# A change to a kernel

A Trainium2 kernel in Tile for eight cores. Each change is traced through the code before it is run; then its result is given, and at the end why.

## The inputs

From the reference program:

~~~python
kernel_name = 'mk_decoder_postln_d1_seqx_r8_2f1f39'
~~~

The reference program's inputs, by name, type and shape, before any split over the cores:

~~~text
x: bfloat16 [16, 64, 512]
ctx_4096: bfloat16 [16, 64, 512]
L0_attn_w_gate: bfloat16 [1376, 512]
L0_attn_w_up: bfloat16 [1376, 512]
L0_attn_w_down: bfloat16 [512, 1376]
L0_xattn_Wq: bfloat16 [512, 512]
L0_xattn_bq: bfloat16 [512]
L0_xattn_Wk: bfloat16 [512, 512]
L0_xattn_bk: bfloat16 [512]
L0_xattn_Wv: bfloat16 [512, 512]
L0_xattn_bv: bfloat16 [512]
L0_xattn_interference: bfloat16 [16, 4, 4]
L0_xattn_amp: bfloat16 [1]
L0_xattn_Wo: bfloat16 [512, 512]
L0_xattn_bo: bfloat16 [512]
L0_ffn_W_base: bfloat16 [512, 512]
L0_ffn_b_base: bfloat16 [512]
L0_ffn_W_router: bfloat16 [8, 512]
L0_ffn_lora_A: bfloat16 [8, 16, 512]
L0_ffn_lora_B: bfloat16 [8, 512, 16]
~~~

## The kernel

This version passes the check below.

~~~python
from concourse import mybir
Alu = mybir.AluOpType
Act = mybir.ActivationFunctionType
AX = mybir.AxisListType
bf = mybir.dt.bfloat16
f16 = mybir.dt.float16
f32 = mybir.dt.float32
u16 = mybir.dt.uint16
i32 = mybir.dt.int32
E = mybir.EngineType
CORES = ("core_a", "core_b", "hbm")
I = 1376
IP = 1408
EPS = 1e-5
MISS = 6
FLAG = 127.5
X = "L0_xattn_"
F = "L0_ffn_"
def input_shard_spec():
    return {"x": (CORES, None, None), "ctx_4096": (CORES, None, None)}
def kernel(tc, ins, outs):
    with (
        tc.sbuf_pool(name="sb", bufs=1) as sb,
        tc.psum_pool(name="ps", bufs=1) as ps,
        tc.manual_schedule(),
    ):
        body(tc, tc.nc, ins, outs, sb, ps)
def body(tc, nc, ins, outs, sb, ps):
    V, S, P, T = nc.vector, nc.scalar, nc.gpsimd, nc.tensor
    x = ins["x"].rearrange("b s h -> (b s) h")
    ctx = ins["ctx_4096"].rearrange("b s h -> (b s) h")
    wg, wu, wd = ins["L0_attn_w_gate"], ins["L0_attn_w_up"], ins["L0_attn_w_down"]
    out = outs[0].rearrange("b s h -> (b s) h")
    BUFS = dict(sc=3, uu=2, yy=2, tp=1)
    def bank(tag, name):
        return ps.tile([128, 512], f32, name=name, tag=tag, bufs=BUFS[tag])
    def bank16(tag, name):
        return ps.tile([128, 1024], bf, name=name, tag=tag, bufs=BUFS[tag])
    def t_load(name, src, shape, q=None):
        t = sb.tile(shape, bf, name=name)
        (q or nc.sync).dma_start(out=t[:], in_=src, transpose=True)
        return t
    def const(name, shape, dtype, value, eng=None):
        t = sb.tile(shape, dtype, name=name)
        (eng or V).memset(t[:], value)
        return t
    def keep_warm(tile, n, rhs=None, lhs=None):
        lhs = ones[:, 0:128] if lhs is None else lhs
        for _ in range(n):
            T.matmul(tile[:], lhs, ones[:] if rhs is None else rhs, start=True, stop=True, skip_group_check=True)
    def transpose4(src, tp, chunks=(0, 1, 2, 3)):
        for c in chunks:
            T.transpose(tp[:, 128 * c:128 * (c + 1)], src[:, 128 * c:128 * (c + 1)], ident[:])
    blocks = ((0, 512), (512, 1024), (1024, I))
    inter = sb.tile([64, 4], bf, name="inter")
    nc.sync.dma_start(out=inter[:], in_=ins[X + "interference"].rearrange("h i j -> (h i) j"))
    wgT = [t_load(f"wgT{i}", wg[a:b, :], [128, 4, b - a]) for i, (a, b) in enumerate(blocks)]
    xn = sb.tile([128, 512], bf, name="xn")
    S.dma_start(out=xn[:], in_=x)
    inter16 = sb.tile([16, 16], bf, name="inter16")
    S.dma_start(out=inter16[:], in_=ins[X + "interference"].rearrange("h i j -> h (i j)"))
    amp = sb.tile([1, 1], bf, name="amp")
    P.dma_start(out=amp[:], in_=ins[X + "amp"][:].unsqueeze(0))
    scr = const("scr", [128, 8], f32, 0.0)
    ones = const("ones", [128, 512], bf, 1.0)
    S.activation(scr[:, 0:1], scr[:, 1:2], Act.Silu)
    bias = const("bias", [128, 4, 512], bf, 0.0)
    rk = const("rk", [128, 512], bf, 0.0)
    cn = sb.tile([128, 512], bf, name="cn")
    wr = sb.tile([8, 512], bf, name="wr")
    wuA = t_load("wuA", wu[0:1024, :], [128, 4, 1024])
    wuB = t_load("wuB", wu[1024:I, :], [128, 4, I - 1024])
    wkT = t_load("wkT", ins[X + "Wk"][:, :], [128, 4, 512])
    wdT = [sb.tile([128, n, 512], bf, name=f"wdT{i}") for i, n in enumerate((4, 6, 1))]
    nc.sync.dma_start(out=wdT[0][:], in_=wd[:, 0:512], transpose=True)
    nc.sync.dma_start(out=wdT[1][:], in_=wd[:, 512:1280], transpose=True)
    nc.sync.dma_start(out=wdT[2][:, 0, :], in_=wd[:, I - 128:I], transpose=True)
    wdc = [wdT[0][:, c, :] for c in range(4)] + [wdT[1][:, c, :] for c in range(6)] + [wdT[2][:, 0, :]]
    wvT = t_load("wvT", ins[X + "Wv"][:, :], [128, 4, 512])
    wqT = t_load("wqT", ins[X + "Wq"][:, :], [128, 4, 512])
    aT = t_load("aT", ins[F + "lora_A"].rearrange("e r d -> (e r) d"), [128, 4, 128])
    woT = t_load("woT", ins[X + "Wo"][:, :], [128, 4, 512])
    wbT = t_load("wbT", ins[F + "W_base"][:, :], [128, 4, 512])
    lb = sb.tile([128, 4, 8, 16], bf, name="lb")
    for c in range(4):
        nc.sync.dma_start(out=lb[:, c], in_=ins[F + "lora_B"][:, 128 * c:128 * (c + 1), :].rearrange("e p r -> p e r"))
    ident = const("ident", [128, 128], bf, 0.0, P)
    P.affine_select(ident[:], ident[:], pattern=[[-1, 128]], compare_op=Alu.not_equal, fill=1.0, base=0, channel_multiplier=1)
    P.dma_start(out=cn[:], in_=ctx)
    selh = const("selh", [16, 512], bf, 0.0, P)
    P.affine_select(
        selh[:].rearrange("p (c d) -> p c d", c=16), selh[:].rearrange("p (c d) -> p c d", c=16),
        pattern=[[-1, 16], [0, 32]], compare_op=Alu.not_equal, fill=1.0, base=0, channel_multiplier=1)
    sel = const("sel", [64, 512], bf, 0.0, P)
    P.affine_select(
        sel[:].rearrange("p (c d i) -> p c d i", c=16, d=8), sel[:].rearrange("p (c d i) -> p c d i", c=16, d=8),
        pattern=[[-4, 16], [0, 8], [-1, 4]], compare_op=Alu.not_equal, fill=1.0, base=0, channel_multiplier=1)
    mhalf = const("mhalf", [128, 1], f32, -0.5, P)
    for i, n in enumerate(("bk", "bq", "bv", "bo")):
        P.dma_start(out=bias[0:1, i, :], in_=ins[X + n][:].unsqueeze(0))
    P.dma_start(out=rk[0:1, :], in_=ins[F + "b_base"][:].unsqueeze(0))
    P.dma_start(out=wr[:], in_=ins[F + "W_router"][:, :])
    mask4 = sb.tile([128, 4], f32, name="mask4")
    V.tensor_reduce(mask4[:], ident[:].rearrange("p (g j) -> p j g", j=4), axis=AX.X, op=Alu.add)
    bdm = sb.tile([128, 32], f32, name="bdm")
    V.tensor_reduce(bdm[:], ident[:].rearrange("p (g j) -> p g j", j=4), axis=AX.X, op=Alu.add)
    bdmx = sb.tile([128, 32, 4], bf, name="bdmx")
    V.tensor_copy(bdmx[:], bdm[:].unsqueeze(2).to_broadcast([128, 32, 4]))
    bdr = sb.tile([128, 4], f32, name="bdr")
    V.tensor_reduce(bdr[:], ident[:].rearrange("p (r j) -> p r j", r=4), axis=AX.X, op=Alu.add)
    eye4 = const("eye4", [128, 4, 4], f32, 0.0)
    for j in range(4):
        V.memset(eye4[:, j, j:j + 1], 1.0)
    gains = sb.tile([128, 5], f32, name="gains")
    for i, gain in enumerate((1.0, 0.8, 0.65, 0.5, 0.4)):
        V.memset(gains[:, i:i + 1], gain / 590.0)
    ya1, yb1 = bank("yy", "ya1"), bank("yy", "yb1")
    y1 = ya1
    keep_warm(y1, 4)
    xtp = bank16("tp", "xtp")
    transpose4(xn, xtp)
    xT = sb.tile([128, 4, 128], bf, name="xT")
    V.tensor_copy(xT[:].rearrange("p c t -> p (c t)"), xtp[:, 0:512])
    keep_warm(y1, 3)
    s16 = sb.tile([128, I], f16, name="s16")
    ab = sb.tile([128, I], f16, name="ab")
    cmp = sb.tile([128, I], f16, name="cmp")
    ones16 = const("ones16", [128, 128], f16, 1.0)
    junk = sb.tile([128, 512], f16, name="junk")
    sums = sb.tile([128, 1], f32, name="sums")
    def gate(i):
        a, b = blocks[i]
        hp = bank("sc", f"h{i}")
        for k in range(4):
            T.matmul(hp[:, 0:b - a], xT[:, k, :], wgT[i][:, k, :], start=(k == 0), stop=(k == 3))
        S.activation(s16[:, a:b], hp[:, 0:b - a], Act.Silu)
    def keys(i):
        a, b = blocks[i]
        V.tensor_scalar(ab[:, a:b].bitcast(u16), s16[:, a:b].bitcast(u16), 0x7FFF, None, op0=Alu.bitwise_and)
    n_sc = [0]
    def sc1(name):
        n_sc[0] += 1
        return sb.tile([128, 1], f32, name=f"{name}{n_sc[0]}")
    cmps = []
    def step(t, n, kt):
        c = sc1("c")
        cm = sb.tile([128, I], f16, name=f"cmp{n_sc[0]}")
        V.tensor_scalar(cm[:, 0:n], ab[:, 0:n], t[:], -float(n // 2), op0=Alu.is_gt, op1=Alu.add, accum_out=c[:])
        t2 = sc1("t")
        V.scalar_tensor_tensor(t2[:], c[:], kt, t[:], op0=Alu.mult, op1=Alu.add)
        cmps.append(cm)
        return t2
    su = sb.tile([128, I], bf, name="su")
    ub = sb.tile([128, I], bf, name="ub")
    def up(i):
        a, b = blocks[i]
        u = bank("sc", f"u{i}")
        for k in range(4):
            rhs = wuA[:, k, a:b] if i < 2 else wuB[:, k, :]
            T.matmul(u[:, 0:b - a], xT[:, k, :], rhs, start=(k == 0), stop=(k == 3))
        S.copy(ub[:, a:b], u[:, 0:b - a])
        P.tensor_tensor(su[:, a:b], s16[:, a:b], ub[:, a:b], op=Alu.mult)
    gate(0)
    apr = bank("uu", "apr")
    for c in range(4):
        T.matmul(apr[:, 32 + 16 * c:48 + 16 * c], selh[:, 128 * c:128 * (c + 1)], inter16[:], start=True, stop=True)
    for c in range(4):
        T.matmul(apr[:, 4 * c:4 * c + 4], sel[:, 128 * c:128 * (c + 1)], inter[:], start=True, stop=True)
    T.matmul(apr[:, 16:17], ones[0:1, 0:128], amp[:], start=True, stop=True)
    keep_warm(y1, 2)
    S.activation(junk[:], s16[:, 0:512], Act.Abs, accum_out=sums[:])
    asb = sb.tile([128, 1], f32, name="asb")
    V.tensor_scalar(asb[:], apr[:, 16:17], 0.1, None, op0=Alu.mult)
    rv = sb.tile([128, 4, 4], f32, name="rv")
    V.scalar_tensor_tensor(rv[:], apr[:, 0:16].rearrange("p (c m) -> p c m", c=4), asb[:],
                           mask4[:].unsqueeze(1).to_broadcast([128, 4, 4]), op0=Alu.mult, op1=Alu.add)
    ra = sb.tile([128, 4, 4, 4], f32, name="ra")
    V.scalar_tensor_tensor(ra[:], apr[:, 32:96].rearrange("p (c j m) -> p c j m", c=4, j=4), asb[:],
                           eye4[:].unsqueeze(1).to_broadcast([128, 4, 4, 4]), op0=Alu.mult, op1=Alu.add)
    tt = sb.tile([128, 4, 4, 4], bf, name="tt")
    for m in range(4):
        V.tensor_tensor(tt[:, m], ra[:, :, :, m], rv[:, :, m].unsqueeze(2).to_broadcast([128, 4, 4]), op=Alu.mult)
    sm = sb.tile([128, 4, 4, 128], bf, name="sm")
    for m in range(4):
        P.tensor_tensor(sm[:, m].rearrange("p c (g j) -> p c g j", j=4),
                        bdmx[:].unsqueeze(1).to_broadcast([128, 4, 32, 4]),
                        tt[:, m].unsqueeze(2).to_broadcast([128, 4, 32, 4]), op=Alu.mult)
    keys(0)
    t = sc1("t")
    V.tensor_scalar(t[:], sums[:], 0.75 / 512, None, op0=Alu.mult)
    kt0 = sb.tile([128, 1], f32, name="kt0")
    V.tensor_scalar(kt0[:, 0:1], sums[:], 0.75 / 512 / 220.0, None, op0=Alu.mult)
    t = step(t, 512, kt0[:, 0:1])
    t = step(t, 512, kt0[:, 0:1])
    gate(1)
    keys(1)
    keep_warm(y1, 2)
    gate(2)
    kt4 = sb.tile([128, 5], f32, name="kt4")
    V.tensor_scalar(kt4[:], gains[:], t[:], None, op0=Alu.mult)
    keys(2)
    keep_warm(y1, 3)
    g = sb.tile([128, IP], bf, name="g")
    V.memset(g[:, 1280:1312], 0.0)
    R = sb.tile([128, 4, 128], bf, name="R")
    P.tensor_tensor(R[:].rearrange("p c (g j) -> p c g j", j=4), bdmx[:].unsqueeze(1).to_broadcast([128, 4, 32, 4]),
                    rv[:].unsqueeze(2).to_broadcast([128, 4, 32, 4]), op=Alu.mult)
    keep_warm(y1, 3)
    ctp = bank16("tp", "ctp")
    transpose4(cn, ctp)
    ctxT = sb.tile([128, 4, 128], bf, name="ctxT")
    S.copy(ctxT[:].rearrange("p c t -> p (c t)"), ctp[:, 0:512])
    keep_warm(y1, 4)
    wrTp = bank16("tp", "wrTp")
    for c in range(4):
        T.transpose(wrTp[:, 8 * c:8 * c + 8], wr[:, 128 * c:128 * (c + 1)], ident[0:8, 0:8])
    bqp = bank("uu", "bqp")
    for c in range(4):
        T.matmul(bqp[:, c:c + 1], bias[0:1, 1, 128 * c:128 * (c + 1)], ones[0:1, 0:1], start=True, stop=True)
    bq = sb.tile([128, 4], f32, name="bq")
    S.copy(bq[:], bqp[:, 0:4])
    wrT = sb.tile([128, 4, 8], bf, name="wrT")
    S.copy(wrT[:].rearrange("p c e -> p (c e)"), wrTp[:, 0:32])
    t = step(t, I, kt4[:, 0:1])
    t = step(t, I, kt4[:, 1:2])
    up(0)
    up(1)
    t = step(t, I, kt4[:, 2:3])
    up(2)
    t = step(t, I, kt4[:, 3:4])
    t = step(t, I, kt4[:, 4:5])
    su_ok = sb.tile([128, 1], f32, name="su_ok")
    vbd = [const(f"vbd{b}", [128, 16, 2, 2, 9], bf, 0.0, P) for b in range(2)]
    for b in range(2):
        P.memset(vbd[b][0:64, :, :, 0, 8:9], 1.0)
        P.memset(vbd[b][64:128, :, :, 1, 8:9], 1.0)
    msm = const("msm", [128, 128], bf, 0.0, P)
    mss = const("mss", [128, 128], bf, 0.0, P)
    rw = const("rw", [128, 512], bf, 0.0, P)
    k4 = [sb.tile([128, 2, 4, 64], bf, name=f"k4{c}") for c in range(4)]
    kpre = sb.tile([128, 4, 128], bf, name="kpre")
    vT = sb.tile([128, 4, 2, 64], bf, name="vT")
    def ctx_proj(i, w, dst, name):
        tile = bank("uu", name)
        for c in range(4):
            T.matmul(tile[:, 128 * c:128 * (c + 1)], bias[:, i, 128 * c:128 * (c + 1)], ones[:, 0:128], start=True, stop=False)
            for k in range(4):
                T.matmul(tile[:, 128 * c:128 * (c + 1)], w[:, k, 128 * c:128 * (c + 1)], ctxT[:, k, :], start=False, stop=(k == 3))
        return lambda: S.copy(dst, tile[:])
    def k4_chunk(c):
        tile = bank("sc", f"k4p{c}")
        for m in range(4):
            T.matmul(tile[:, 128 * m:128 * (m + 1)], sm[:, m, c, :], kpre[:, c, :], start=True, stop=True)
        S.copy(k4[c][:].rearrange("p b m k -> p m b k"), tile[:].rearrange("p (m b k) -> p m b k", m=4, b=2))
    def v_mix(b, eng, tag):
        tile = bank(tag, f"vp{b}")
        for c in range(4):
            for j in range(2):
                T.matmul(tile[64 * j:64 * j + 64, 128 * c:128 * (c + 1)], vT[:, c, b, :], R[:, c, :], start=True, stop=True)
        for j in range(2):
            pj = slice(64 * j, 64 * (j + 1))
            src = tile[pj, :].rearrange("p (h d n j) -> p h n j d", h=16, d=8, n=2, j=2)[:, :, :, j, :]
            eng(vbd[b][pj, :, :, j, 0:8], src)
    halves = (slice(0, 256), slice(256, 512))
    def down(tg, key, op, t, ya, yb, meanwhile=lambda i: None):
        for y, cols in zip((ya, yb), halves):
            T.matmul(y[:, 0:256], ident[:], xn[:, cols], start=True, stop=False, skip_group_check=True)
        for a, b, o in ((0, 512, 0), (512, 1024, 512), (1024, 1280, 1024), (1280, I, 1312)):
            V.scalar_tensor_tensor(g[:, o:o + b - a], key[:, a:b], t[:], su[:, a:b], op0=op, op1=Alu.mult)
        gT = [sb.tile([128, 4, 128], bf, name=f"gT{q}{tg}") for q in range(3)]
        def g_trans(q):
            lo, hi = 4 * q, min(4 * q + 4, 11)
            tp = bank16("sc", f"gtp{q}{tg}")
            for c in range(lo, hi):
                T.transpose(tp[:, 128 * (c - lo):128 * (c - lo + 1)], g[:, 128 * c:128 * (c + 1)], ident[:])
            S.copy(gT[q][:, 0:hi - lo, :].rearrange("p c t -> p (c t)"), tp[:, 0:128 * (hi - lo)])
        def part(lo, hi, y, cols):
            for c in range(lo, hi):
                T.matmul(y[:, 0:256], gT[c // 4][:, c % 4, :], wdc[c][:, cols], start=False, stop=(c == 10), skip_group_check=True)
        g_trans(0)
        g_trans(1)
        S.activation(scr[:, 2:3], scr[:, 1:2], Act.Exp)
        part(0, 4, ya, halves[0])
        part(0, 4, yb, halves[1])
        g_trans(2)
        meanwhile(0)
        part(4, 10, ya, halves[0])
        part(4, 10, yb, halves[1])
        part(10, 11, ya, halves[0])
        part(10, 11, yb, halves[1])
    def stats(ya, yb, name, eps):
        st = sb.tile([128, 2, 6], f32, name=f"st{name}")
        V.bn_stats(st[:, 0], ya[:, 0:256])
        V.bn_stats(st[:, 1], yb[:, 0:256])
        mv = sb.tile([128, 2], f32, name=f"mv{name}")
        V.bn_aggr(mv[:], st[:])
        ve = sb.tile([128, 1], f32, name=f"ve{name}")
        if eps is None:
            V.tensor_scalar(ve[:], mv[:, 1:2], EPS, None, op0=Alu.add)
        else:
            V.tensor_tensor(ve[:], mv[:, 1:2], eps[:], op=Alu.add)
        rs = sb.tile([128, 1], f32, name=f"rs{name}")
        P.tensor_tensor(rs[:], ve[:], mhalf[:], op=Alu.pow)
        return mv, ve, rs
    def apply(ya, yb, mv, rs, name):
        nm = sb.tile([128, 1], f32, name=f"nm{name}")
        V.tensor_scalar(nm[:], mv[:, 0:1], -1.0, None, op0=Alu.mult)
        ca, cb = (sb.tile([128, 256], f32, name=f"c{name}{h}") for h in "ab")
        S.activation(cb[:], yb[:, 0:256], Act.Identity, bias=nm[:])
        V.tensor_scalar(ca[:], ya[:, 0:256], nm[:], None, op0=Alu.add)
        da, db = (sb.tile([128, 256], bf, name=f"x{name}{h}") for h in "ab")
        V.tensor_scalar(da[:], ca[:], rs[:], None, op0=Alu.mult)
        S.mul(db[:], cb[:], rs[:])
        return da, db
    def transpose_evac(da, db, pa, pb, name, fill=lambda: None):
        res = []
        for d, p, h in ((da, pa, "a"), (db, pb, "b")):
            for c in range(2):
                T.transpose(p[:, 128 * c:128 * (c + 1)], d[:, 128 * c:128 * (c + 1)], ident[:])
            t_ = sb.tile([128, 2, 128], bf, name=f"{name}{h}")
            o, i_ = t_[:].rearrange("p c t -> p (c t)"), p[:, 0:256]
            if h == "b":
                fill()
            V.tensor_copy(o, i_) if h == "a" else S.copy(o, i_)
            res += [t_[:, 0, :], t_[:, 1, :]]
        return res
    def q_proj(h, x1T, qbd, tg):
        qp = bank("uu", f"qp{h}{tg}")
        for c2 in range(2):
            c = 2 * h + c2
            o = qp[:, 128 * c2:128 * (c2 + 1)]
            for k in range(4):
                T.matmul(o, wqT[:, k, 128 * c:128 * (c + 1)], x1T[k], start=(k == 0), stop=(k == 3))
        for c2 in range(2):
            for b in range(2):
                t_ = sb.tile([128, 4, 64], bf, name=f"q{h}{c2}{b}{tg}")
                o = 128 * c2 + 64 * b
                c = 2 * h + c2
                V.scalar_tensor_tensor(t_[:], qp[:, o:o + 64].unsqueeze(1).to_broadcast([128, 4, 64]), bq[:, c:c + 1],
                                       bdr[:].unsqueeze(2).to_broadcast([128, 4, 64]), op0=Alu.add, op1=Alu.mult)
                qbd[2 * h + c2, b] = t_
    def attention(tg, x1a, x1b, qbd, y2a, y2b, max_bias, between, av_tag):
        ri = sb.tile([128, 4, 16], f32, name=f"ri{tg}")
        osb = [sb.tile([128, 128], bf, name=f"osb{c}{tg}") for c in range(4)]
        oT = [sb.tile([128, 128], bf, name=f"oT{c}{tg}") for c in range(4)]
        pT, avs = {}, {}
        def exps(c, b):
            sc = bank("sc", f"sc{c}{b}{tg}")
            if max_bias is not None:
                max_bias(sc, c, b)
            for mp in range(2):
                T.matmul(sc[:, 256 * mp:256 * (mp + 1)], k4[c][:, b, 2 * mp:2 * mp + 2].rearrange("p m k -> p (m k)"),
                         qbd[c, b][:].rearrange("p r q -> p (r q)"), start=(max_bias is None), stop=True, skip_group_check=True)
            p = sb.tile([128, 2, 4, 64], bf, name=f"p{c}{b}{tg}")
            S.activation(p[:].rearrange("p m r q -> p (m r q)"), sc[:], Act.Exp, scale=8.0 ** -0.5)
            pT[c, b] = p
        def av(c, b):
            if b == 0:
                avs[c] = bank(av_tag, f"av{c}{tg}")
            for r in range(4):
                for mp in range(2):
                    T.matmul(avs[c][64 * b:64 * b + 64, 36 * r + 18 * mp:36 * r + 18 * mp + 18], pT[c, b][:, mp, r, :],
                             vbd[b][:, 4 * c + r, mp].rearrange("p j d -> p (j d)"), start=True, stop=True)
        def normalise(c):
            avv = avs[c][:, 0:144].rearrange("p (r m d) -> p r m d", r=4, m=4)
            V.reciprocal(ri[:, c], avv.rearrange("p r m d -> p (r m) d")[:, :, 8])
            V.tensor_tensor(osb[c][:].rearrange("p (r d m) -> p r d m", r=4, d=8), avv[:, :, :, 0:8].rearrange("p r m d -> p r d m"),
                            ri[:, c].rearrange("p (r m) -> p r m", r=4).unsqueeze(2).to_broadcast([128, 4, 8, 4]), op=Alu.mult)
        def o_trans(c):
            tp = bank16("tp", f"otp{c}{tg}")
            T.transpose(tp[:, 0:128], osb[c][:], ident[:])
            V.tensor_copy(oT[c][:], tp[:, 0:128])
        def o_proj(c):
            for y, cols in zip((y2a, y2b), halves):
                T.matmul(y[:, 0:256], oT[c][:], woT[:, c, cols], start=False, stop=(c == 3), skip_group_check=True)
        exps(0, 0)
        exps(0, 1)
        between(0)
        exps(1, 0)
        av(0, 0)
        exps(1, 1)
        av(0, 1)
        normalise(0)
        exps(2, 0)
        av(1, 0)
        exps(2, 1)
        av(1, 1)
        normalise(1)
        o_trans(0)
        exps(3, 0)
        av(2, 0)
        exps(3, 1)
        for y, xh, cols in zip((y2a, y2b), (x1a, x1b), halves):
            T.matmul(y[:, 0:256], ident[:], xh[:], start=True, stop=False, skip_group_check=True)
            T.matmul(y[:, 0:256], ones[:, 0:128], bias[:, 3, cols], start=False, stop=False, skip_group_check=True)
        av(2, 1)
        normalise(2)
        o_trans(1)
        av(3, 0)
        between(1)
        av(3, 1)
        normalise(3)
        o_proj(0)
        o_trans(2)
        o_proj(1)
        between(2)
        o_trans(3)
        o_proj(2)
        between(3)
        o_proj(3)
        return ri
    a1s = sb.tile([128, 136], f32, name="a1s")
    aTc = sb.tile([128, 4, 128], bf, name="aTc")
    wrTc = sb.tile([128, 4, 8], bf, name="wrTc")
    lbT = sb.tile([128, 512], bf, name="lbT")
    e2 = sb.tile([128, 1], f32, name="e2")
    def ffn_sums():
        ar = bank("tp", "ar")
        for k in range(4):
            T.matmul(ar[:, 0:128], ones[:, 0:128], aT[:, k, :], start=(k == 0), stop=(k == 3))
        for k in range(4):
            T.matmul(ar[:, 128:136], ones[:, 0:128], wrT[:, k, :], start=(k == 0), stop=(k == 3))
        S.mul(a1s[:], ar[:, 0:136], -1.0 / 512)
        P.tensor_tensor(wrTc[:], wrT[:], a1s[:, 128:136].unsqueeze(1).to_broadcast([128, 4, 8]), op=Alu.add)
        P.tensor_tensor(aTc[:], aT[:], a1s[:, 0:128].unsqueeze(1).to_broadcast([128, 4, 128]), op=Alu.add)
    wbs = {}
    def ffn_base_sums(ks):
        if ks[0] == 0:
            wbs[0] = bank("sc", "wbs")
        for k in ks:
            T.matmul(wbs[0][:], ones[:, 0:128], wbT[:, k, :], start=(k == 0), stop=(k == 3))
    def ffn(tg, y2a, y2b, za, zb, flag=lambda i: None):
        yba, ybb = (sb.tile([128, 256], bf, name=f"yb{h}{tg}") for h in "ab")
        S.copy(yba[:], y2a[:, 0:256])
        S.copy(ybb[:], y2b[:, 0:256])
        st = sb.tile([128, 2, 6], f32, name=f"st2{tg}")
        V.bn_stats(st[:, 0], y2a[:, 0:256])
        V.bn_stats(st[:, 1], y2b[:, 0:256])
        x2T = transpose_evac(yba, ybb, bank16("tp", f"x2pa{tg}"), bank16("sc", f"x2pb{tg}"), f"x2T{tg}", lambda: flag(-1))
        mv2 = sb.tile([128, 2], f32, name=f"mv2{tg}")
        V.bn_aggr(mv2[:], st[:])
        ve2 = sb.tile([128, 1], f32, name=f"ve2{tg}")
        V.tensor_scalar(ve2[:], mv2[:, 1:2], EPS, None, op0=Alu.add)
        rs2 = sb.tile([128, 1], f32, name=f"rs2{tg}")
        P.tensor_tensor(rs2[:], ve2[:], mhalf[:], op=Alu.pow)
        P.tensor_tensor(mss[:, 0:1], ve2[:], rs2[:], op=Alu.mult)
        P.tensor_scalar(msm[:, 0:1], mv2[:, 0:1], -1.0, None, op0=Alu.mult)
        P.tensor_scalar(e2[:], ve2[:], EPS, None, op0=Alu.mult)
        flag(0)
        lg, hh = bank("sc", f"lg{tg}"), bank("sc", f"hh{tg}")
        for c in range(4):
            T.matmul(lg[:, 0:8], x2T[c], wrTc[:, c, :], start=(c == 0), stop=(c == 3))
        for c in range(4):
            T.matmul(hh[:, 0:128], x2T[c], aTc[:, c, :], start=(c == 0), stop=(c == 3))
        zs = ((za, yba, halves[0]), (zb, ybb, halves[1]))
        for z, yh, cols in zs:
            T.matmul(z[:, 0:256], ident[:], yh[:], start=True, stop=False, skip_group_check=True)
        flag(1)
        for z, yh, cols in zs:
            for c in range(4):
                T.matmul(z[:, 0:256], x2T[c], wbT[:, c, cols], start=False, stop=False, skip_group_check=True)
        m8 = sb.tile([128, 8], f32, name=f"m8{tg}")
        V.max(m8[:], lg[:, 0:8])
        ld = sb.tile([128, 8], f32, name=f"ld{tg}")
        V.tensor_scalar(ld[:], lg[:, 0:8], m8[:, 0:1], None, op0=Alu.subtract)
        ex = sb.tile([128, 8], f32, name=f"ex{tg}")
        S.activation(ex[:], ld[:], Act.Exp, scale=rs2[:])
        flag(2)
        wun = sb.tile([128, 8], f32, name=f"wun{tg}")
        den = sb.tile([128, 1], f32, name=f"den{tg}")
        V.scalar_tensor_tensor(wun[:], lg[:, 0:8], m8[:, 1:2], ex[:], op0=Alu.is_ge, op1=Alu.mult, accum_out=den[:])
        rden = sb.tile([128, 1], f32, name=f"rden{tg}")
        V.reciprocal(rden[:], den[:])
        hw = sb.tile([128, 128], bf, name=f"hw{tg}")
        V.scalar_tensor_tensor(hw[:].rearrange("p (e r) -> p e r", r=16), hh[:, 0:128].rearrange("p (e r) -> p e r", r=16), rden[:],
                               wun[:].unsqueeze(2).to_broadcast([128, 8, 16]), op0=Alu.mult, op1=Alu.mult)
        msp = bank16("tp", f"msp{tg}")
        T.transpose(msp[:, 0:128], msm[:], ident[:])
        T.transpose(msp[:, 128:256], mss[:], ident[:])
        msT = sb.tile([128, 256], bf, name=f"msT{tg}")
        S.copy(msT[:], msp[:, 0:256])
        for z, yh, cols in zs:
            T.matmul(z[:, 0:256], msT[:, 0:128], rw[:, cols], start=False, stop=False, skip_group_check=True)
            T.matmul(z[:, 0:256], msT[:, 128:256], rk[:, cols], start=False, stop=False, skip_group_check=True)
        flag(4)
        hwTp = bank16("tp", f"hwTp{tg}")
        T.transpose(hwTp[:, 0:128], hw[:], ident[:])
        hwT = sb.tile([128, 128], bf, name=f"hwT{tg}")
        V.tensor_copy(hwT[:], hwTp[:, 0:128])
        for z, yh, cols in zs:
            T.matmul(z[:, 0:256], hwT[:], lbT[:, cols], start=False, stop=True, skip_group_check=True)
    ctx_proj(0, wkT, kpre[:].rearrange("p c k -> p (c k)"), "kp")()
    def k4_two(i):
        k4_chunk(0)
        k4_chunk(1)
    down("", ab, Alu.is_gt, t, ya1, yb1, k4_two)
    cnt = sb.tile([128, 1], f32, name="cnt")
    V.tensor_scalar(cmp[:], ab[:], t[:], -float(I // 2), op0=Alu.is_gt, op1=Alu.add, accum_out=cnt[:])
    cnt2 = sb.tile([128, 1], f32, name="cnt2")
    V.tensor_tensor(cnt2[:], cnt[:], cnt[:], op=Alu.mult)
    V.tensor_scalar(su_ok[:], cnt2[:], MISS * MISS + 0.5, None, op0=Alu.is_le)
    mv1, ve1, rs1 = stats(ya1, yb1, "1", None)
    k4_chunk(2)
    k4_chunk(3)
    v_evac = ctx_proj(2, wvT, vT[:].rearrange("p c b k -> p (c b k)"), "vps")
    keep_warm(bank("tp", "warm"), 3)
    x1a, x1b = apply(ya1, yb1, mv1, rs1, "1")
    v_evac()
    x1T = transpose_evac(x1a, x1b, bank16("tp", "x1pa"), bank16("sc", "x1pb"), "x1T")
    qbd = {}
    v_mix(0, S.copy, "uu")
    q_proj(0, x1T, qbd, "")
    v_mix(1, S.copy, "sc")
    y2a, y2b = bank("yy", "y2a"), bank("yy", "y2b")
    def between(i):
        if i == 0:
            q_proj(1, x1T, qbd, "")
        if i == 1:
            ffn_sums()
        if i == 2:
            ffn_base_sums((0, 1))
        if i == 3:
            ffn_base_sums((2,))
    ri = attention("", x1a, x1b, qbd, y2a, y2b, None, between, "uu")
    riv = ri[:].rearrange("p c s -> p (c s)")
    ric = sb.tile([128, 64], f32, name="ric")
    same = sb.tile([128, 64], f32, name="same")
    nin = sb.tile([128, 1], f32, name="nin")
    okp = sb.tile([128, 1], bf, name="okp")
    fi = sb.tile([1, 1], i32, name="fi")
    za, zb = bank("uu", "za"), bank("uu", "zb")
    fl = {}
    def flag(i):
        if i == -1:
            for k in (3,):
                T.matmul(wbs[0][:], ones[:, 0:128], wbT[:, k, :], start=False, stop=True)
            wbs[1] = bank16("sc", "lbTp")
            for c in range(4):
                T.transpose(wbs[1][:, 128 * c:128 * (c + 1)], lb[:, c].rearrange("p e r -> p (e r)"), ident[:])
        if i == 0:
            S.copy(rw[0:1, :], wbs[0][0:1, :])
            S.mul(lbT[:], wbs[1][:, 0:512], 2.0)
        if i == 2:
            V.tensor_scalar(ric[:], riv, 1e-30, 1e30, op0=Alu.max, op1=Alu.min)
            V.scalar_tensor_tensor(same[:], ric[:], 1.0, riv, op0=Alu.mult, op1=Alu.is_equal, accum_out=nin[:])
            V.scalar_tensor_tensor(okp[:], nin[:], 63.5, su_ok[:], op0=Alu.is_ge, op1=Alu.mult)
        if i == 4:
            fl[0] = bank("tp", "flp")
            T.matmul(fl[0][0:1, 0:1], okp[:], ones[:, 0:1], start=True, stop=True)
            V.tensor_scalar(fi[:], fl[0][0:1, 0:1], FLAG, None, op0=Alu.is_lt)
            fl[1] = nc.values_load(fi[0:1, 0:1], engines=[E.PE, E.DVE, E.Activation, E.Pool], min_val=0, max_val=1)
    ffn("", y2a, y2b, za, zb, flag)
    with tc.If(fl[1] > 0, preferred_fallthrough_block=False):
        key = ab[:].bitcast(u16)
        lo = const("lo", [128, 1], f32, 0.0)
        up_ = sb.tile([128, 1], f32, name="up_")
        cc_ = sb.tile([128, 1], f32, name="cc_")
        ge = sb.tile([128, 1], f32, name="ge")
        for bit in range(14, -1, -1):
            V.tensor_scalar(up_[:], lo[:], float(1 << bit), None, op0=Alu.add)
            V.tensor_scalar(cmp[:], key, up_[:], 0.0, op0=Alu.is_ge, op1=Alu.add, accum_out=cc_[:])
            V.tensor_scalar(ge[:], cc_[:], float(I // 2) - 0.5, float(1 << bit), op0=Alu.is_ge, op1=Alu.mult)
            V.tensor_tensor(lo[:], lo[:], ge[:], op=Alu.add)
        zc, zd = bank("yy", "yc1"), bank("yy", "yd1")
        down("s", key, Alu.is_ge, lo, zc, zd)
        mv1s, ve1s, rs1s = stats(zc, zd, "1s", None)
        xa, xb = apply(zc, zd, mv1s, rs1s, "1s")
        xTs = transpose_evac(xa, xb, bank16("tp", "x1pas"), bank16("sc", "x1pbs"), "x1Ts")
        qs = {}
        qbank = bank("sc", "qbank")
        for c in range(4):
            o = qbank[:, 128 * c:128 * (c + 1)]
            T.matmul(o, bias[:, 1, 128 * c:128 * (c + 1)], ones[:, 0:128], start=True, stop=False)
            for k in range(4):
                T.matmul(o, wqT[:, k, 128 * c:128 * (c + 1)], xTs[k], start=False, stop=(k == 3))
        for c in range(4):
            for b in range(2):
                t_ = sb.tile([128, 4, 64], bf, name=f"q{c}{b}s")
                o = 128 * c + 64 * b
                V.tensor_tensor(t_[:], qbank[:, o:o + 64].unsqueeze(1).to_broadcast([128, 4, 64]),
                                bdr[:].unsqueeze(2).to_broadcast([128, 4, 64]), op=Alu.mult)
                qs[c, b] = t_
        mx = const("mx", [128, 128], bf, 0.0)
        for c in range(4):
            for rp in range(2):
                sc = bank("sc", f"mxs{c}{rp}")
                for r2 in range(2):
                    for b in range(2):
                        T.matmul(sc[64 * b:64 * b + 64, 256 * r2:256 * (r2 + 1)], qs[c, b][:, 2 * rp + r2, :],
                                 k4[c][:, b].rearrange("p m k -> p (m k)"), start=True, stop=True)
                o = 16 * c + 8 * rp
                V.tensor_reduce(mx[:, o:o + 8], sc[:].rearrange("p (s k) -> p s k", k=64), axis=AX.X, op=Alu.max, negate=True)
        mxp = bank16("tp", "mxp")
        T.transpose(mxp[:, 0:128], mx[:], ident[:])
        mxT = sb.tile([128, 128], bf, name="mxT")
        V.tensor_copy(mxT[:], mxp[:, 0:128])
        sel2 = const("sel2", [128, 32, 2, 64], bf, 0.0, P)
        P.affine_select(
            sel2[:].rearrange("p n j k -> p (n j) k"), sel2[:].rearrange("p n j k -> p (n j) k"),
            pattern=[[-1, 64], [0, 64]], compare_op=Alu.not_equal, fill=1.0, base=0, channel_multiplier=1)
        def max_bias(sc, c, b):
            for mp in range(2):
                for r in range(4):
                    T.matmul(sc[:, 256 * mp + 64 * r:256 * mp + 64 * (r + 1)], sel2[:, 8 * c + 2 * r + mp].rearrange("p j k -> p (j k)"),
                             mxT[:, 64 * b:64 * b + 64], start=(mp == 0 and r == 0), stop=False, skip_group_check=True)
        y2c, y2d = bank("yy", "y2c"), bank("yy", "y2d")
        attention("s", xa, xb, qs, y2c, y2d, max_bias, lambda i: None, "sc")
        ffn("s", y2c, y2d, za, zb)
    ea, eb = (sb.tile([128, 8, 256], bf, name=f"every{h}") for h in "ab")
    o3 = out.rearrange("(r p) f -> p r f", p=128)
    with tc.collective(replica_groups=[list(range(8))], shared_outs=[ea[:], eb[:]], sems=2) as cc:
        ra_, rb_ = cc.sems
        cc.wait_entry_barrier(synchronizes=[ea[:], eb[:]])
        mv3, ve3, rs3 = stats(za, zb, "3", e2)
        x3a, x3b = apply(za, zb, mv3, rs3, "3")
        cc.remote_dma_broadcast_einops(ea[:], x3a[:], remote_sem=ra_, repeat="R p f -> S p R f")
        cc.remote_dma_broadcast_einops(eb[:], x3b[:], remote_sem=rb_, repeat="R p f -> S p R f")
        cc.wait_inc(ra_, 16, acquire=[ea[:]])
        cc.wait_inc(rb_, 16, acquire=[eb[:]])
    nc.sync.dma_start(out=o3[:, :, 0:256], in_=ea[:])
    nc.scalar.dma_start(out=o3[:, :, 256:512], in_=eb[:])
~~~

## The check

Each version is built for the chip and then run in the instruction-level simulator with its race detector on. The run must end, and the outputs must be finite and agree with the reference within bounds. A version can fail by a data race, a semaphore race, a deadlock, NaN or inf, wrong values, a read of memory that it has not written, or a refusal by the build. The simulator fills memory that was never written with NaN and refuses most reads of bytes that still belong to an earlier tile. Tile gives a tile its slot at its first write; tiles of one tag take their slots in the order in which the code first writes them, while other ready work may be reordered; a deadlock over slots is found when the kernel is built.

## Change 1, to the kernel above

~~~diff
--- before.py
+++ after.py
@@ -74,7 +74,6 @@
     wdT = [sb.tile([128, n, 512], bf, name=f"wdT{i}") for i, n in enumerate((4, 6, 1))]
     nc.sync.dma_start(out=wdT[0][:], in_=wd[:, 0:512], transpose=True)
     nc.sync.dma_start(out=wdT[1][:], in_=wd[:, 512:1280], transpose=True)
-    nc.sync.dma_start(out=wdT[2][:, 0, :], in_=wd[:, I - 128:I], transpose=True)
     wdc = [wdT[0][:, c, :] for c in range(4)] + [wdT[1][:, c, :] for c in range(6)] + [wdT[2][:, 0, :]]
     wvT = t_load("wvT", ins[X + "Wv"][:, :], [128, 4, 512])
     wqT = t_load("wqT", ins[X + "Wq"][:, :], [128, 4, 512])
@@ -87,6 +86,8 @@
     ident = const("ident", [128, 128], bf, 0.0, P)
     P.affine_select(ident[:], ident[:], pattern=[[-1, 128]], compare_op=Alu.not_equal, fill=1.0, base=0, channel_multiplier=1)
     P.dma_start(out=cn[:], in_=ctx)
+    wdn = sb.tile([128, 4, 96], bf, name="wdn")
+    P.dma_start(out=wdn[:], in_=wd[:, 1280:I].rearrange("(c p) i -> p c i", p=128))
     selh = const("selh", [16, 512], bf, 0.0, P)
     P.affine_select(
         selh[:].rearrange("p (c d) -> p c d", c=16), selh[:].rearrange("p (c d) -> p c d", c=16),
@@ -98,7 +99,7 @@
     mhalf = const("mhalf", [128, 1], f32, -0.5, P)
     for i, n in enumerate(("bk", "bq", "bv", "bo")):
         P.dma_start(out=bias[0:1, i, :], in_=ins[X + n][:].unsqueeze(0))
-    P.dma_start(out=rk[0:1, :], in_=ins[F + "b_base"][:].unsqueeze(0))
+    P.dma_start(out=rk[1:2, :], in_=ins[F + "b_base"][:].unsqueeze(0))
     P.dma_start(out=wr[:], in_=ins[F + "W_router"][:, :])
     mask4 = sb.tile([128, 4], f32, name="mask4")
     V.tensor_reduce(mask4[:], ident[:].rearrange("p (g j) -> p j g", j=4), axis=AX.X, op=Alu.add)
@@ -201,7 +202,8 @@
     keys(2)
     keep_warm(y1, 3)
     g = sb.tile([128, IP], bf, name="g")
-    V.memset(g[:, 1280:1312], 0.0)
+    V.memset(g[:, I:IP], 0.0)
+    P.memset(wdT[2][96:128], 0.0)
     R = sb.tile([128, 4, 128], bf, name="R")
     P.tensor_tensor(R[:].rearrange("p c (g j) -> p c g j", j=4), bdmx[:].unsqueeze(1).to_broadcast([128, 4, 32, 4]),
                     rv[:].unsqueeze(2).to_broadcast([128, 4, 32, 4]), op=Alu.mult)
@@ -211,6 +213,10 @@
     ctxT = sb.tile([128, 4, 128], bf, name="ctxT")
     S.copy(ctxT[:].rearrange("p c t -> p (c t)"), ctp[:, 0:512])
     keep_warm(y1, 4)
+    wdp = bank16("tp", "wdp")
+    for c in range(4):
+        T.transpose(wdp[0:96, 128 * c:128 * (c + 1)], wdn[:, c, :], ident[:])
+    S.copy(wdT[2][0:96, 0, :], wdp[0:96, 0:512])
     wrTp = bank16("tp", "wrTp")
     for c in range(4):
         T.transpose(wrTp[:, 8 * c:8 * c + 8], wr[:, 128 * c:128 * (c + 1)], ident[0:8, 0:8])
@@ -235,8 +241,6 @@
         P.memset(vbd[b][0:64, :, :, 0, 8:9], 1.0)
         P.memset(vbd[b][64:128, :, :, 1, 8:9], 1.0)
     msm = const("msm", [128, 128], bf, 0.0, P)
-    mss = const("mss", [128, 128], bf, 0.0, P)
-    rw = const("rw", [128, 512], bf, 0.0, P)
     k4 = [sb.tile([128, 2, 4, 64], bf, name=f"k4{c}") for c in range(4)]
     kpre = sb.tile([128, 4, 128], bf, name="kpre")
     vT = sb.tile([128, 4, 2, 64], bf, name="vT")
@@ -265,8 +269,8 @@
     def down(tg, key, op, t, ya, yb, meanwhile=lambda i: None):
         for y, cols in zip((ya, yb), halves):
             T.matmul(y[:, 0:256], ident[:], xn[:, cols], start=True, stop=False, skip_group_check=True)
-        for a, b, o in ((0, 512, 0), (512, 1024, 512), (1024, 1280, 1024), (1280, I, 1312)):
-            V.scalar_tensor_tensor(g[:, o:o + b - a], key[:, a:b], t[:], su[:, a:b], op0=op, op1=Alu.mult)
+        for a, b in blocks:
+            V.scalar_tensor_tensor(g[:, a:b], key[:, a:b], t[:], su[:, a:b], op0=op, op1=Alu.mult)
         gT = [sb.tile([128, 4, 128], bf, name=f"gT{q}{tg}") for q in range(3)]
         def g_trans(q):
             lo, hi = 4 * q, min(4 * q + 4, 11)
@@ -284,10 +288,8 @@
         part(0, 4, yb, halves[1])
         g_trans(2)
         meanwhile(0)
-        part(4, 10, ya, halves[0])
-        part(4, 10, yb, halves[1])
-        part(10, 11, ya, halves[0])
-        part(10, 11, yb, halves[1])
+        part(4, 11, ya, halves[0])
+        part(4, 11, yb, halves[1])
     def stats(ya, yb, name, eps):
         st = sb.tile([128, 2, 6], f32, name=f"st{name}")
         V.bn_stats(st[:, 0], ya[:, 0:256])
@@ -373,26 +375,26 @@
         def o_proj(c):
             for y, cols in zip((y2a, y2b), halves):
                 T.matmul(y[:, 0:256], oT[c][:], woT[:, c, cols], start=False, stop=(c == 3), skip_group_check=True)
+        for y, xh, cols in zip((y2a, y2b), (x1a, x1b), halves):
+            T.matmul(y[:, 0:256], ident[:], xh[:], start=True, stop=False, skip_group_check=True)
+            T.matmul(y[:, 0:256], ones[:, 0:128], bias[:, 3, cols], start=False, stop=False, skip_group_check=True)
         exps(0, 0)
         exps(0, 1)
         between(0)
         exps(1, 0)
+        exps(1, 1)
         av(0, 0)
-        exps(1, 1)
         av(0, 1)
         normalise(0)
         exps(2, 0)
+        exps(2, 1)
         av(1, 0)
-        exps(2, 1)
         av(1, 1)
         normalise(1)
         o_trans(0)
         exps(3, 0)
+        exps(3, 1)
         av(2, 0)
-        exps(3, 1)
-        for y, xh, cols in zip((y2a, y2b), (x1a, x1b), halves):
-            T.matmul(y[:, 0:256], ident[:], xh[:], start=True, stop=False, skip_group_check=True)
-            T.matmul(y[:, 0:256], ones[:, 0:128], bias[:, 3, cols], start=False, stop=False, skip_group_check=True)
         av(2, 1)
         normalise(2)
         o_trans(1)
@@ -443,7 +445,7 @@
         V.tensor_scalar(ve2[:], mv2[:, 1:2], EPS, None, op0=Alu.add)
         rs2 = sb.tile([128, 1], f32, name=f"rs2{tg}")
         P.tensor_tensor(rs2[:], ve2[:], mhalf[:], op=Alu.pow)
-        P.tensor_tensor(mss[:, 0:1], ve2[:], rs2[:], op=Alu.mult)
+        P.tensor_tensor(msm[:, 1:2], ve2[:], rs2[:], op=Alu.mult)
         P.tensor_scalar(msm[:, 0:1], mv2[:, 0:1], -1.0, None, op0=Alu.mult)
         P.tensor_scalar(e2[:], ve2[:], EPS, None, op0=Alu.mult)
         flag(0)
@@ -455,10 +457,10 @@
         zs = ((za, yba, halves[0]), (zb, ybb, halves[1]))
         for z, yh, cols in zs:
             T.matmul(z[:, 0:256], ident[:], yh[:], start=True, stop=False, skip_group_check=True)
-        flag(1)
         for z, yh, cols in zs:
             for c in range(4):
                 T.matmul(z[:, 0:256], x2T[c], wbT[:, c, cols], start=False, stop=False, skip_group_check=True)
+            flag(1 if z is za else 5)
         m8 = sb.tile([128, 8], f32, name=f"m8{tg}")
         V.max(m8[:], lg[:, 0:8])
         ld = sb.tile([128, 8], f32, name=f"ld{tg}")
@@ -476,15 +478,13 @@
                                wun[:].unsqueeze(2).to_broadcast([128, 8, 16]), op0=Alu.mult, op1=Alu.mult)
         msp = bank16("tp", f"msp{tg}")
         T.transpose(msp[:, 0:128], msm[:], ident[:])
-        T.transpose(msp[:, 128:256], mss[:], ident[:])
-        msT = sb.tile([128, 256], bf, name=f"msT{tg}")
-        S.copy(msT[:], msp[:, 0:256])
+        msT = sb.tile([128, 128], bf, name=f"msT{tg}")
+        S.copy(msT[:], msp[:, 0:128])
+        flag(4)
+        hwTp = bank16("sc", f"hwTp{tg}")
+        T.transpose(hwTp[:, 0:128], hw[:], ident[:])
         for z, yh, cols in zs:
-            T.matmul(z[:, 0:256], msT[:, 0:128], rw[:, cols], start=False, stop=False, skip_group_check=True)
-            T.matmul(z[:, 0:256], msT[:, 128:256], rk[:, cols], start=False, stop=False, skip_group_check=True)
-        flag(4)
-        hwTp = bank16("tp", f"hwTp{tg}")
-        T.transpose(hwTp[:, 0:128], hw[:], ident[:])
+            T.matmul(z[:, 0:256], msT[:], rk[:, cols], start=False, stop=False, skip_group_check=True)
         hwT = sb.tile([128, 128], bf, name=f"hwT{tg}")
         V.tensor_copy(hwT[:], hwTp[:, 0:128])
         for z, yh, cols in zs:
@@ -503,7 +503,6 @@
     k4_chunk(2)
     k4_chunk(3)
     v_evac = ctx_proj(2, wvT, vT[:].rearrange("p c b k -> p (c b k)"), "vps")
-    keep_warm(bank("tp", "warm"), 3)
     x1a, x1b = apply(ya1, yb1, mv1, rs1, "1")
     v_evac()
     x1T = transpose_evac(x1a, x1b, bank16("tp", "x1pa"), bank16("sc", "x1pb"), "x1T")
@@ -538,15 +537,16 @@
             for c in range(4):
                 T.transpose(wbs[1][:, 128 * c:128 * (c + 1)], lb[:, c].rearrange("p e r -> p (e r)"), ident[:])
         if i == 0:
-            S.copy(rw[0:1, :], wbs[0][0:1, :])
+            S.copy(rk[0:1, :], wbs[0][0:1, :])
             S.mul(lbT[:], wbs[1][:, 0:512], 2.0)
         if i == 2:
             V.tensor_scalar(ric[:], riv, 1e-30, 1e30, op0=Alu.max, op1=Alu.min)
             V.scalar_tensor_tensor(same[:], ric[:], 1.0, riv, op0=Alu.mult, op1=Alu.is_equal, accum_out=nin[:])
             V.scalar_tensor_tensor(okp[:], nin[:], 63.5, su_ok[:], op0=Alu.is_ge, op1=Alu.mult)
-        if i == 4:
+        if i == 1:
             fl[0] = bank("tp", "flp")
             T.matmul(fl[0][0:1, 0:1], okp[:], ones[:, 0:1], start=True, stop=True)
+        if i == 4:
             V.tensor_scalar(fi[:], fl[0][0:1, 0:1], FLAG, None, op0=Alu.is_lt)
             fl[1] = nc.values_load(fi[0:1, 0:1], engines=[E.PE, E.DVE, E.Activation, E.Pool], min_val=0, max_val=1)
     ffn("", y2a, y2b, za, zb, flag)
~~~

### Trace

1. The diff in its order:
 - The third transposing load of `wdT[2]` is removed.
 - New SBUF tile `wdn` [128,4,96] is loaded on the gpsimd queue from `wd[:, 1280:I]`.
 - `b_base` moves from `rk` row 0 to row 1.
 - `g[:, I:IP]` is zeroed instead of 1280:1312, and gpsimd zeroes `wdT[2][96:128]`.
 - `wdp` (tag `tp`) takes four transposes, then a scalar copy into `wdT[2][0:96, 0, :]`.
 - `mss` and `rw` are removed.
 - `down` uses `blocks` for `g`, and `part(4, 11)` merges two ranges.
 - In `attention` the `y2` seeding moves to the front, and three `exps`/`av` pairs swap.
 - The square-root value goes to `msm[:, 1:2]`.
 - `flag(1)` moves into the loop over `zs`, with a `flag(5)` for the second half.
 - `msT` becomes [128,128], `flag(4)` moves up, `hwTp` goes to tag `sc`, and one rank-two matmul replaces two.
 - The `warm` bank is removed.
 - `flag(0)` copies `wbs` into `rk[0:1]`.
 - The `okp` matmul into `flp` moves from `i == 4` to `i == 1`.

2. Is `wdT[2]` complete and correctly indexed? `wdn[p, c, i]` is `wd[128c+p, 1280+i]`. The transpose of `wdn[:, c, :]`, [128,96], gives 96 partitions by 128 columns, at `wdp[0:96, 128c:128c+128]`, so `wdp[i, d] = wd[d, 1280+i]`. Bf16 output in unit step with even runs meets the paired-word rule for transposes in the Trainium skill's page "PSUM — Partial Sum Buffer". Rows 0..95 come from `S.copy`, rows 96..127 from the memset starting at partition 96. Only written partitions of `wdp` are read. Every row of `wdc[10]` has a writer before `down`.

3. Does `g` match? `blocks` are (0,512), (512,1024), (1024,1376); columns 1376..1407 are zeroed. Chunk 10 is 1280..1407: its first 96 columns pair with rows 0..95 of `wdT[2]`, the last 32 are zero on both sides. The old layout put zeros first, because the old load began at I-128 = 1248; the new one begins at 1280. The numbers agree.

4. Does `part(4, 11)` keep the accumulation? For c = 4, 7, 10 it indexes `gT[1][0]`, `gT[1][3]`, `gT[2][2]`, and `stop` still falls on c = 10. `g_trans(2)` handles chunks 8..10 and precedes it. This closes.

5. Is the moved seeding of `y2a`, `y2b` safe? Both use tag `yy`, two slots, after `ya1`, `yb1`. The last readers of those are in `apply`, which precedes `attention`. `x1a`, `x1b` are written there too. The `start=True` matmul is now earlier than every `o_proj`, and it is the only one in its bank. The bank has columns 0..255 of one group. Sound.

6. Do the swapped `exps` and `av` run out of `sc` slots? Before `between(2)`, scores are copied out by an Exp that depends on nothing later, so each of three slots frees in turn. `av(0,0)` reads `pT[0,0]`, already produced. The normal path has `av` in `uu`, alternating between two slots, each released by its `normalise`. No cycle appears. In the spare path `av_tag` is `sc`: one `av` bank is held while scores use the remaining two, and each score bank frees through its own Exp. That closes too.

7. Does the rank-two correction hold? `msm` column 0 is -mean and column 1 is `ve2 * rs2`; the other columns are zero from the constant. Transposed, rows 0 and 1 meet `rk` rows 0 (`wbs`) and 1 (`b_base`), giving -mean·wbs + sd·b_base, which is the old sum of two matmuls. The remaining rows of `rk` are zero from `const`. `flag(0)` writes `rk[0:1]` before the matmul.

8. Tag `sc` in `ffn`: `wbs`, `x2pb`, `lbTp`, `lg`, `hh`, `hwTp`. `lg` and `hh` need two of the first three released, and `hwTp` another; their readers (the copies of `x2pb`, `rk`, `lbT`) come before these. No knot there.

9. Tag `tp` in `ffn` has one slot: `x2pa`, then `flp`, then `msp`. Can `msp` ever get the slot from `flp`? The reader of `flp` is `V.tensor_scalar(fi[:], fl[0][0:1, 0:1], ...)` in `flag(4)`, written after the `msp` transposes. The vector work ahead of it (`wun`, `rden`, `hw`) needs `lg`, `hh`, `ex`, and none of that needs `msp`. So vector can reach the reader while the tensor engine holds at `msp`. The tag by itself makes no cycle.

10. Who has written `okp` when `flag(1)` reads it? The calls in `ffn` run in this order: `flag(-1)`, `flag(0)`, the `zs` seeds, the `za` matmuls, `flag(1)`, the `zb` matmuls, `flag(5)`, then `m8`, `ld`, `ex`, `flag(2)`, and later `flag(4)`. The changed branch is `if i == 1:` with `T.matmul(fl[0][0:1, 0:1], okp[:], ones[:, 0:1], start=True, stop=True)`. The only write of `okp` is `V.scalar_tensor_tensor(okp[:], nin[:], 63.5, su_ok[:], ...)` under `if i == 2:`, an unchanged branch.

11. Could the order be mended by dependency tracking? Dependencies come from the order of the code: a read followed by a write gives write-after-read, so the vector write is held behind the matmul rather than the reverse. `okp = sb.tile([128, 1], bf, name="okp")` carries no initial memset, and `okp` occurs nowhere earlier. `su_ok` is written in advance, but that is a different tile. Thus the stationary operand of this matmul, all 128 partitions by 2 bytes, has no earlier producer. The first call is the ordinary path, not under `tc.If`, so every run meets it.

12. Weighing: the weight, correction, attention and slot changes all close. The `okp` read before its only write is certain on every schedule. NaN in `flp` would be a later face of the same fault; the read itself comes first. The forecast is a read of memory never written, at the flag matmul in `flag(1)`.

Verdict before the run: it reads memory that it has not written, or goes out of bounds (chance of passing: 3 in 100).

### Result

The version read memory that it had not written, or went out of bounds.

~~~text
concourse.bass_interp.WorkerFailure: Worker process crashed during simulation: 1 (exit code 1), 2 (exit code 1), 3 (exit code 1), 4 (exit code 1), 5 (exit code 1), 6 (exit code 1), 7 (exit code 1), 8 (exit code 1)
Worker 1 raised RuntimeError: Attempt to read data for sbuf tensor okp_778 (id: 144) accessed memory that's uninitialized
(The other workers' errors are in this exception's `raised`, and on stderr.)
~~~

## Trying a fix

Step 10 found it: `okp_778` is the tile `okp`, read by the `flag(1)` matmul on all eight workers. Its producers can run at `flag(0)`, since `riv` and `su_ok` are ready. The read into `fi` moves before `msp`, so the single `tp` slot frees in code order.

~~~diff
--- before.py
+++ after.py
@@ -540,5 +540,5 @@
             S.copy(rk[0:1, :], wbs[0][0:1, :])
             S.mul(lbT[:], wbs[1][:, 0:512], 2.0)
-        if i == 2:
+        if i == 0:
             V.tensor_scalar(ric[:], riv, 1e-30, 1e30, op0=Alu.max, op1=Alu.min)
             V.scalar_tensor_tensor(same[:], ric[:], 1.0, riv, op0=Alu.mult, op1=Alu.is_equal, accum_out=nin[:])
@@ -547,6 +547,7 @@
             fl[0] = bank("tp", "flp")
             T.matmul(fl[0][0:1, 0:1], okp[:], ones[:, 0:1], start=True, stop=True)
+        if i == 2:
+            V.tensor_scalar(fi[:], fl[0][0:1, 0:1], FLAG, None, op0=Alu.is_lt)
         if i == 4:
-            V.tensor_scalar(fi[:], fl[0][0:1, 0:1], FLAG, None, op0=Alu.is_lt)
             fl[1] = nc.values_load(fi[0:1, 0:1], engines=[E.PE, E.DVE, E.Activation, E.Pool], min_val=0, max_val=1)
     ffn("", y2a, y2b, za, zb, flag)
~~~

The order becomes `okp` at 0, the matmul at 1, `fi` at 2 and the register load at 4, so every read has an earlier writer. `flp` has its reader before `msp` asks for the one `tp` slot. No tile is added. What remains is a second fault that the first one hid, in the rebuilt `wdT[2]`, the joined `rk` rows or the spare path. These recount cleanly. Chance of passing: 87 in 100.

The patched version passed the check.

The run confirms that the patched version passes the check; it was not run on a chip. The patch cures the fault and keeps the early matmul. The `fi` hunk was not tested alone, and the cure of the `okp` read does not rest on it. The matmul could instead follow `flag(2)`.

## Why change 1 failed

The deciding rule, that most reads of bytes never written are refused, this matmul's among them, comes from the check and its message. Before the change the matmul stood under `if i == 4:`, called after `flag(2)`, and that order protected it.

A chip would be harmed by the code: the matmul would take leftover SBUF bytes, `fi` and `fl[1]` would follow from them, and the `tc.If` arm that recomputes a missed threshold or softmax could be skipped. No chip was run.

The trace in hindsight. Steps 10 and 11 decided it, and the result bears them out. The patched version keeps the changes of steps 2 to 8, so its pass settles their doubts for the check on the path that ran. Whether the run entered the `tc.If` arm is not shown, so the values of that arm stay untested; its slots were checked when the kernel was built. The patch moved the reader of `flp` ahead of `msp`, so its pass does not test the `tp` order of step 9. The first run does: that version was built and reached the simulator, and a deadlock over slots would have been found at the build. The trace named no second fault, and the run showed none.

To carry over. When a read moves to another numbered callback, such as from `i == 4` to `i == 1`, write out the order in which the callbacks are called, and check that the write of every operand, here `okp` in `flag(2)`, comes before the new call.
